# A change to a kernel

A Trainium2 kernel in raw Bass for eight cores. Each change is traced through the code before it is run; then its result is given, and at the end why.

## The inputs

The reference program's inputs, by name, type and shape, before any split over the cores:

~~~text
x: float32 [8, 1024, 128]
adj: int32 [1024, 1024]
L0_gnn_Wq: float32 [128, 128]
L0_gnn_bq: float32 [128]
L0_gnn_Wk: float32 [128, 128]
L0_gnn_bk: float32 [128]
L0_gnn_Wv: float32 [128, 128]
L0_gnn_bv: float32 [128]
L0_gnn_Wo: float32 [128, 128]
L0_gnn_bo: float32 [128]
L0_gnn_gamma: float32 [128]
L0_gnn_beta: float32 [128]
L1_gnn_W: float32 [128, 128]
L1_gnn_a: float32 [256, 1]
L2_gnn_wq: float32 [128, 128]
L2_gnn_bq: float32 [128]
L2_gnn_wk: float32 [128, 128]
L2_gnn_bk: float32 [128]
L2_gnn_wv: float32 [128, 128]
L2_gnn_bv: float32 [128]
L2_gnn_wo: float32 [128, 128]
L2_gnn_bo: float32 [128]
L3_gnn_W: float32 [8, 128, 16]
L3_gnn_a_src: float32 [8, 16]
L3_gnn_a_dst: float32 [8, 16]
L3_gnn_beta_tilde: float32 []
L3_gnn_W_out: float32 [128, 128]
~~~

## The kernel

This version passes the check below. Parts that the changes do not touch are left out, as marked.

~~~python
from contextlib import ExitStack
import numpy as np
import concourse.bass as bass
from concourse import mybir
F32 = mybir.dt.float32
F32R = mybir.dt.float32r
BF16 = mybir.dt.bfloat16
I32 = mybir.dt.int32
ACT = mybir.ActivationFunctionType
ALU = mybir.AluOpType
AX = mybir.AxisListType
P = 128
B, N, D = 8, 1024, 128
T = N // P
HALF = 512
NH = N // HALF
H0, DH0 = 4, 32
H3, DH3 = 8, 16
SLOT3 = 32
SCALE = 1.0 / float(np.sqrt(DH0))
E_HI, E_LO = float(np.exp(10.0)), float(np.exp(-10.0))
BIG = 1e38
FLOOR = -1e30
ALPHA = 0.2
# ... lines 25 to 27 left out
RING = 6
# ... lines 29 to 35 left out
EDGES_EARLY = 5
UNITS2 = T * H0
EARLY_HEADS = 1
WARM = 4
# ... lines 40 to 45 stand in the diff
G0_DONE = 13
FACTORS_SPREAD = (2, 3, 0, 1, 7, 4, 5, 6)
ROW_TILE = 32
FACTORS_KEPT = (3, 7, 2, 6)
# ... lines 50 to 60 left out
WQ, WK, WV, WO = 0, 1, 2, 3
# ... lines 62 to 67 left out
SQUARE = len(MATRICES)
BV0, BO0, GAMMA, BETA, BV2, BO2, A1, _, A3_SRC, A3_DST = range(10)
SIGNALS = (
    "x_in0 x_in1 weights0_in weights_in rows_in x_stored "
    "consts biased "
    "mask0_ready edge_relu amax_t cap_ready mask1_ready "
    "amax_tr amax_row amax_b adjf "
    "beta_e beta_ready wa_ready "
    "g_ready edge_ready maskN_ready v3_zero "
    "dve_link act_link pool_link "
    "k_psum q_psum k0_ready q0_ready k_hi q_hi k_split q_split stack_psum k_stacked q_stacked "
# ... lines 79 to 86 stand in the diff
class Links:
    def __init__(self, eng, sem):
        self.eng, self.sem, self.n = eng, sem, 0
    def __call__(self, ins):
# ... lines 91 to 93 left out
def blocks(ap):
    return ap.rearrange("p (t d) -> p t d", d=P)
def spread(ap, n):
    return ap.unsqueeze(2).broadcast_to((ap.shape[0], ap.shape[1], n))
def repeat(ap, n):
    return ap.unsqueeze(1).broadcast_to((ap.shape[0], n, ap.shape[1]))
def build(nc, a, out):
    with ExitStack() as ctx:
        def sb(name, shape, dt=F32):
            return ctx.enter_context(nc.sbuf_tensor(name, shape, dt))
        def sem(name):
            return ctx.enter_context(nc.semaphore(name))
        edge = sb("edge", [P, T, N])
        mask1 = sb("mask1", [P, T, N], BF16)
        maskB = sb("maskB", [P, T, N], BF16)
        wT = sb("wT", [P, SQUARE, P])
        w1 = sb("w1", [P, P + 1])
        w3 = sb("w3", [P, P + H3])
        w3s = sb("w3s", [P, H3])
        w3w = sb("w3w", [P, 2, P])
# ... lines 114 to 116 left out
        ident = sb("ident", [P, P])
        ones = sb("ones", [P, P])
        beta3 = sb("beta3", [P, 4])
        identB = sb("identB", [P, P], BF16)
        onesB = sb("onesB", [P, 1], BF16)
# ... lines 122 to 126 left out
        xs = sb("xs", [P, N])
        hn = sb("hn", [P, N])
        hT = sb("hT", [P, N])
        vn = sb("vn", [P, N])
        ring = sb("ring", [P, RING, N])
        pair = sb("pair", [P, 2, N])
        tA, tB, tC = (sb(n, [P, N]) for n in ("tA", "tB", "tC"))
        pT = [tA[:], tC[:], xin[:], pair[:, 0, :], pair[:, 1, :], tB[:], hn[:], hT[:]]
        mask_free = maskB[:].rearrange("p t n -> p (t n)").bitcast(F32)
        fac3 = {3: pair[:, 0, :], 7: pair[:, 1, :], 6: xin[:], 2: mask_free[:, 0:N]}
        empty_row = mask_free[0:1, N:2 * N]
        scratch = pair[:, 1, :]
        cn3 = hn[:]
        v3 = sb("v3", [P, T, H3, SLOT3])
# ... lines 141 to 146 stand in the diff
        dm1, c1, d1, rz1 = (small1[:, i, :] for i in range(4))
        v1 = pair[:].rearrange("p a (t c) -> p (a t) c", c=256)
# ... lines 149 to 157 stand in the diff
        dm3, c3, d3, nc3 = (t.rearrange("p (t h) -> p t h", h=H3) for t in (dm3, c3, d3, nc3))
        rz3 = rz3.rearrange("p (g w) -> p g w", g=2)
        with nc.sbuf_tensor("kq0", [P, 2, N], F32) as kq0:
            k0T, q0T = kq0[:, 0, :], kq0[:, 1, :]
        with (nc.sbuf_tensor("parts", [P, 4, N], F32R) as parts,
              nc.sbuf_tensor("stacks", [P, 2 * H0, N], F32R) as stacks):
# ... lines 164 to 169 stand in the diff
        acc = ctx.enter_context(nc.psum_tensor("acc", [P, NH, HALF], F32))
        def slot0(u):
            return (u if u < O0_AT else u + 1) % 3
        slot = [psum[:, i, :] for i in range(3)]
        def cap(u):
            return pair[:, 0, CAPPED.index(u) % 2 * HALF:(CAPPED.index(u) % 2 + 1) * HALF]
        def stack_at(i, h, of_q):
# ... lines 177 to 182 stand in the diff
            if k in by_gpsimd(n):
                return pool_ring3[POOL_ORDER.index((n, k)) % len(pool_ring3)]
            return ring3[VECTOR_ORDER.index((n, k)) % len(ring3)]
        sums3 = acc[:].rearrange("p i c -> p (i c)")
        sums3_nat = [slot[0], slot[1]]
        sums1 = [slot[2].rearrange("p (t c) -> p t c", c=256), acc[:].rearrange("p i (t c) -> p (i t) c", c=256)]
        hx = hn[:]
# ... lines 190 to 192 left out
        S = {name: sem(name) for name in SIGNALS.split()}
# ... lines 194 to 197 left out
        def _(sp):
# ... lines 199 to 201 left out
            sp.dma_start(wT[:, 0:4, :], a["matrices"][:, 0:4, :]).then_inc(S["weights0_in"], 16)
# ... lines 203 to 205 left out
            sp.dma_start(wT[:, 4:SQUARE, :], a["matrices"][:, 4:SQUARE, :]).then_inc(S["weights_in"], 16)
            sp.dma_start(w1[:, 0:P], a["L1_gnn_W"]).then_inc(S["weights_in"], 16)
            sp.dma_start(w3[:, 0:P], a["L3_gnn_W"]).then_inc(S["weights_in"], 16)
            sp.dma_start(beta3[:, 0:1], a["L3_gnn_beta_tilde"].broadcast_to((P, 1))).then_inc(S["weights_in"], 16)
# ... lines 210 to 214 left out
            for i in range(NH):
                cs = slice(i * HALF, (i + 1) * HALF)
                sp.wait_ge(S["x_done"], i + 1)
                sp.dma_start(out[:, cs], xs[:, cs]).then_inc(S["x_stored"], 16)
            sp.wait_ge(S["x_stored"], NH * 16)
        n_weights = 16 * 4
        @block.gpsimd
        def _(pool):
            link = Links(pool, S["pool_link"])
# ... lines 224 to 238 stand in the diff
            link(pool.memset(pick_q[:].bitcast(F32), 0.0))
            pool.tensor_copy(identB[:], ident[:])
            for picked, at in ((pick_k, 1), (pick_k, 3), (pick_q, 2), (pick_q, 3)):
                last = pool.tensor_copy(picked[:, :, at, :], ident[:].rearrange("p (h f) -> p h f", h=H0))
            last.then_inc(S["consts"], 1)
            for i in range(2):
                inverse_deviation(i)
            pool.wait_ge(S["hT_psum"], 2)
# ... lines 247 to 249 left out
            pool.tensor_tensor(blocks(xin[:]), blocks(xin[:]), repeat(rows[:, BETA, :], T),
                               ALU.add).then_inc(S["biased"], 1)
# ... lines 252 to 259 left out
            for m in range(CHUNKS0):
# ... lines 261 to 265 left out
                if m % T and m < CHUNKS0 - 1:
# ... lines 267 to 270 left out
                    pool.tensor_tensor(ctx0[:, half], ctx0[:, half], part0[:, m % 2, :],
                                       ALU.add).then_inc(S["ctx0_added"], 1)
# ... lines 273 to 276 left out
            pool.wait_ge(S["h_ready"], 4)
            for c in range(T):
                if c == 1:
                    for i in range(2):
                        inverse_deviation(i)
                    pool.wait_ge(S["h_ready"], 6)
# ... lines 283 to 297 stand in the diff
                    tile = tile3(n, k)
                    pool.wait_ge(S["t3_ready"], POOL_ORDER.index((n, k)) + 1)
                    pool.tensor_tensor(tile, tile, edge[:, n % T, :], ALU.mult).then_inc(S["p3_pool"], 1)
        @block.tensor
        def _(pe):
            mm = nc.tensor.matmul
            def transpose_blocks(dst, src):
# ... lines 305 to 307 left out
            def transpose_half(dst, src, i):
                for t in range(i * T // 2, (i + 1) * T // 2):
                    last = nc.tensor.transpose(dst[:, t * P:(t + 1) * P], src[:, t * P:(t + 1) * P], ident[:])
                return last
            def keep_clock(dst, products):
                for _ in range(products):
                    mm(dst, ident[:], ident[:], start=True, stop=True)
# ... lines 315 to 320 stand in the diff
                          start=True, stop=True)
            def project_rows(dst, lhs, w, i):
                for t in range(i * T // 2, (i + 1) * T // 2):
                    last = mm(dst[:, t * P:(t + 1) * P], lhs[:, t * P:(t + 1) * P], w, start=True, stop=True)
                return last
# ... lines 326 to 329 left out
            def stack_heads(i, heads=range(H0)):
                cs = slice(i * HALF, (i + 1) * HALF)
                for s in range(2 * heads[0], 2 * heads[-1] + 2):
                    h, of_q = s // 2, s % 2
                    picked, shift = ((pick_k, 1), (pick_q, 2))[of_q]
# ... lines 335 to 340 left out
                    dst = stack_at(i, h, of_q)
                    mm(dst, flat[:, shift * DH0:shift * DH0 + P], parts[:, 0, cs], start=True, stop=False)
                    mm(dst, flat[:, 0:P], parts[:, 1, cs], start=False, stop=True).then_inc(S["stack_psum"], 1)
            def first_projections():
# ... lines 345 to 347 left out
                for i in range(NH):
                    pe.wait_ge(S["hT_ready"], i + 1)
# ... lines 350 to 353 left out
            def queries_keys():
                for i in range(NH):
# ... lines 356 to 358 left out
                    project_T(2, slot[0], wT[:, 4 + WK, :], i).then_inc(S["k_psum"], 1)
# ... lines 360 to 365 left out
            def layer0():
                def scores(n):
# ... lines 368 to 373 left out
                    dst = [slot[slot0(2 * n + h // 2)][:, h % 2 * HALF:(h % 2 + 1) * HALF] for h in range(H0)]
# ... lines 375 to 386 left out
                def values(m):
                    c = m % T
                    pe.wait_ge(S["p0_ready"], 2 * m + 2)
                    if m == 0:
                        pe.wait_ge(S["v_ready"], 1)
                    for k, read, done in ((1, "z0_read", "z0_done"), (0, "ctx0_read", "pv0_done")):
                        if m >= 1:
                            pe.wait_ge(S[read], m)
                        for h in range(H0):
                            lhs = vn[:, c * P + h * DH0:c * P + (h + 1) * DH0] if k == 0 else ones[:, 0:DH0]
                            last = mm(acc[h * DH0:(h + 1) * DH0, k, :], lhs,
                                      ring[:, (2 * m + h // 2) % RING, (h % 2) * HALF:(h % 2 + 1) * HALF],
                                      start=True, stop=True)
                        last.then_inc(S[done], 1)
# ... lines 401 to 414 left out
                late = range(T // 2, T)
# ... lines 416 to 429 left out
            def layer1():
                sums = acc[:].rearrange("p i c -> p (i c)")
                def values(i):
                    for t in range(i * T // 2, (i + 1) * T // 2):
                        last = mm(psum[:, t // 4, t % 4 * 256:t % 4 * 256 + P + 1], hT[:, t * P:(t + 1) * P], w1[:],
                                  start=True, stop=True)
                    return last
                for i in range(2):
                    h_transposed(1, i, sums)
                    if i == 0:
                        pe.wait_ge(S["amax_t"], 1)
                        nc.tensor.transpose(slot[1][0:1, 0:P], amax[:, 0:1], ident[:]).then_inc(S["amax_tr"], 1)
                        pe.wait_ge(S["wa_ready"], 1)
                    project_T(1, sums, wa1[:, 1:2].broadcast_to((P, P)), i).then_inc(S["d1_psum"], 1)
                    project_T(1, slot[2], wa1[:, 0:1].broadcast_to((P, P)), i).then_inc(S["s1_psum"], 1)
                    if i == 0:
                        pe.wait_ge(S["o0_read"], NH)
# ... lines 447 to 467 left out
            def layer2():
                def scores(w):
                    blk, h = w // H0, w % H0
                    if w >= 2:
                        pe.wait_ge(S["nm2_ready"], w - 1)
                    for i in range(NH):
                        cs = slice(i * HALF, (i + 1) * HALF)
                        last = mm(slot[1 - w % 2][:, cs], qs[:, h, blk * P:(blk + 1) * P], ks[:, h, cs],
                                  start=True, stop=True)
                    last.then_inc(S["s2_ready"], 1)
# ... lines 478 to 488 stand in the diff
                    for c in range(part * T // H0, (part + 1) * T // H0):
                        for h in range(H0):
                            last = mm(acc[h * DH0:(h + 1) * DH0, blk // 4, blk % 4 * P:(blk % 4 + 1) * P],
                                      vn[:, c * P + h * DH0:c * P + (h + 1) * DH0],
                                      pT[(H0 * blk + h) % PT_RING][:, c * P:(c + 1) * P],
                                      start=(c == 0), stop=(c == T - 1))
                    if part == H0 - 1:
                        last.then_inc(S["pv2_done"], 1)
                pe.wait_ge(S["k_stacked"], stacked(1, H0 - 1))
# ... lines 498 to 503 stand in the diff
                    if w >= T_LAG:
# ... lines 505 to 548 stand in the diff
                    return mm(dst[i], ident[rs, at:at + 1].broadcast_to((ROW_TILE, P)), tB[rs, cs],
                              start=True, stop=True)
                def row_factors(heads, dsts):
                    for at, (h, dst) in enumerate(zip(heads, dsts)):
                        for i in range(NH):
                            last = row_factor(h, dst, i, (2 * at + i) % 4)
# ... lines 555 to 557 left out
                pe.wait_ge(S["r3_ready"], NH)
# ... lines 559 to 564 left out
                for n in range(CHUNKS3):
# ... lines 566 to 570 left out
                    if n == G0_DONE:
                        pe.wait_ge(S["o3_ready"], 1)
                        pe.wait_ge(S["p3_ready"], VECTOR_ORDER.index((CHUNKS3 - 1, 0)) + 1)
                        transpose_blocks(sums3_nat[0], tA).then_inc(S["on3_psum"], 1)
# ... lines 575 to 612 left out
        def _(act):
            link = Links(act, S["act_link"])
            go = nc.scalar.activation
# ... lines 616 to 620 left out
            def h_transposed(layer, halves=range(2), at=0):
                for i in halves:
                    act.wait_ge(S["hT_psum"], 2 * layer + i + 1)
                    cs = slice(i * HALF, (i + 1) * HALF)
                    src = acc[:, i, :] if layer == 1 else slot[at][:, cs]
                    go(hT[:, cs], src, ACT.Relu, accum_out=hsum[:, i:i + 1]).then_inc(S["hT_ready"], 1)
# ... lines 627 to 645 left out
            def layer0():
# ... lines 647 to 651 left out
                def inverse_sums(m):
                    act.wait_ge(S["z0_done"], m + 1)
                    if m >= 2:
                        act.wait_ge(S["ctx0_read"], m - 1)
                    go(rzs[:, m % 2, :], acc[:, 1, :], ACT.Ln).then_inc(S["z0_read"], 1)
                    act.wait_ge(S["z0_read"], m + 1)
                    go(rzs[:, m % 2, :], rzs[:, m % 2, :], ACT.Exp, scale=-1.0).then_inc(S["rz0_ready"], 1)
# ... lines 659 to 671 left out
            def edge_powers(chunks):
                for c in chunks:
                    act.wait_ge(S["mask1_ready"], c + 1)
                    link(go(edge[:, c, :], edge[:, c, :], ACT.Ln, scale=amax[:, 3:4], bias=amax[:, 4:5]))
                    go(edge[:, c, :], edge[:, c, :], ACT.Exp, scale=beta3[:, 2:3]).then_inc(S["g_ready"], 1)
            def layer1():
                act.wait_ge(S["s1_shifted"], 1)
                go(tB[:, 0:HALF], tA[:, 0:HALF], ACT.Exp, scale=-(1 - ALPHA)).then_inc(S["r1_ready"], 1)
                act.wait_ge(S["dm1_ready"], 1)
                go(c1, dm1, ACT.Exp, scale=1 - ALPHA)
                go(d1, dm1, ACT.Exp, scale=ALPHA).then_inc(S["c1_ready"], 1)
                act.wait_ge(S["s1_shifted"], 2)
                go(tB[:, HALF:N], tA[:, HALF:N], ACT.Exp, scale=-(1 - ALPHA)).then_inc(S["r1_ready"], 1)
                view = psum[:, 0:2, :].rearrange("p s (k c) -> p (s k) c", c=256)
                act.wait_ge(S["c1_ready"], 1)
                for c in range(T):
                    go(v1[:, c, 0:P], view[:, c, 0:P], ACT.Copy, scale=d1[:, c:c + 1]).then_inc(S["v1_ready"], 1)
# ... lines 689 to 691 left out
                def negative(i):
                    cs = slice(i * HALF, (i + 1) * HALF)
                    act.wait_ge(S["neg1_ready"], i + 1)
                    go(tC[:, cs], tC[:, cs], ACT.Exp).then_inc(S["e1_ready"], 1)
# ... lines 696 to 704 left out
            def layer2():
                def weights(w):
                    act.wait_ge(S["nm2_ready"], w + 1)
                    go(ring[:, w % RING, :], ring[:, w % RING, :], ACT.Exp, scale=-1.0,
                       bias=nm2[:, w:w + 1], accum_out=z2[:, w:w + 1]).then_inc(S["p2_ready"], 1)
                def copy_odd(w):
# ... lines 711 to 741 stand in the diff
                accs = acc[:].rearrange("p i c -> p (i c)")
                act.wait_ge(S["nc3_ready"], 1)
                keep_factors(3, accs)
                for n in range(CHUNKS3):
                    g, c = n // T, n % T
                    for k in by_gpsimd(n):
                        h = 4 * g + k
                        before = POOL_ORDER.index((n, k)) - len(pool_ring3)
                        if before >= 0:
                            act.wait_ge(S["pv3_done"], POOL_ORDER[before][0] + 1)
                        act.wait_ge(S["fac3_ready"], FACTORS_KEPT.index(h) + 1)
                        tile = tile3(n, k)
                        link(go(tile, fac3[h], ACT.Relu, bias=nc3[:, c, h:h + 1]))
                        go(tile, tile, ACT.Identity, bias=c3[:, c, h:h + 1]).then_inc(S["t3_ready"], 1)
                    if n == 1:
                        keep_factors(7, accs)
                        act.wait_ge(S["p3_ready"], VECTOR_ORDER.index((1, 2)) + 1)
                        keep_factors(2, slot[2])
                    if n == T:
                        keep_factors(6, slot[2])
                    if n == T + 1:
                        act.wait_ge(S["pv3_done"], T)
                        go(tA[:], sums3, ACT.Copy).then_inc(S["o3_ready"], 1)
                for i in range(2):
                    act.wait_ge(S["pv3_done"], CHUNKS3 + i)
                    cs = slice(i * HALF, (i + 1) * HALF)
                    go(tC[:, cs], sums3[:, cs], ACT.Copy).then_inc(S["o3_ready"], 1)
                for i in range(2):
                    cs = slice(i * HALF, (i + 1) * HALF)
                    act.wait_ge(S["cT3_psum"], i + 1)
                    go(tA[:, cs], slot[2][:, cs], ACT.Copy).then_inc(S["cT3_ready"], 1)
            act.wait_ge(S["x_in1"], 16)
            act.dma_start(rows[:].rearrange("p r c -> p (r c)"),
                          a["rows"].broadcast_to((P, (A3_DST + 1) * P))).then_inc(S["rows_in"], 16)
# ... lines 776 to 783 left out
            h_transposed(1, [0])
            edge_masks(range(4, T))
            h_transposed(1, [1])
            layer1()
# ... lines 788 to 794 stand in the diff
            link = Links(v, S["dve_link"])
            stats, isds = [0], [0]
            def half_blocks(i):
                return range(T) if i is None else range(i * T // 2, (i + 1) * T // 2)
            def block_stats(i, src):
                for t in half_blocks(i):
                    last = v.bn_stats(bnst[:, t, :], src[:, t * P:(t + 1) * P])
                link(last)
            def norm_stats(i, src):
                block_stats(i, src)
                half_stats(i)
            def half_stats(i):
                for t in half_blocks(i):
                    last = v.bn_aggr(mv[:, t, :], bnst[:, t, :])
                last.then_inc(S["var_ready"], 1)
                stats[0] += 1
            def wait_for_rstd():
                isds[0] += 1
                v.wait_ge(S["isd_ready"], isds[0])
            def norm_apply(i, dst, src):
                wait_for_rstd()
                for t in half_blocks(i):
                    bs = slice(t * P, (t + 1) * P)
                    last = v.tensor_scalar(dst[:, bs], src[:, bs], mv[:, t, 0:1], rstd[:, t:t + 1],
                                           ALU.subtract, ALU.mult)
                return last
            def values(k):
                v.wait_ge(S["v_psum"], k + 1)
                if k == 0:
                    v.wait_ge(S["rows_in"], 16)
                v.tensor_tensor(blocks(vn[:]), blocks(acc[:].rearrange("p i c -> p (i c)")),
                                repeat(rows[:, (BV0, BV2)[k], :], T), ALU.add).then_inc(S["v_ready"], 1)
            def layer0_mask(c):
                v.wait_ge(adjT_in[c], 16)
                v.tensor_scalar(maskB[:, c, :], edge[:, c, :].bitcast(I32), 0.0, -BIG, ALU.is_equal,
                                ALU.mult).then_inc(S["mask0_ready"], 1)
# ... lines 831 to 848 left out
            def edges_as_floats(c):
                v.tensor_scalar(edge[:, c, :], edge[:, c, :].bitcast(I32), 0.0, 0.0, ALU.max, ALU.max,
                                accum_out=largest[:, c:c + 1]).then_inc(S["edge_relu"], 1)
# ... lines 852 to 873 left out
            def layer0():
# ... lines 875 to 884 left out
                def scale(m):
# ... lines 886 to 890 left out
                    dst = part0[:, m % 2, :] if m % T else ctx0[:, half]
# ... lines 892 to 959 left out
            def layer1():
                def shift(i):
                    cs = slice(i * HALF, (i + 1) * HALF)
                    v.wait_ge(S["s1_psum"], i + 1)
                    v.tensor_scalar(tA[:, cs], slot[2][:, cs], dmax1[:, 0:1], -100.0, ALU.add,
                                    ALU.max).then_inc(S["s1_shifted"], 1)
# ... lines 966 to 971 left out
                v.tensor_scalar(dm1, view[:, :, P], dmax1[:, 0:1], None, ALU.subtract).then_inc(S["dm1_ready"], 1)
# ... lines 973 to 976 left out
                for c in range(T):
                    v.wait_ge(S["mask1_ready"], c + 1)
                    v.scalar_tensor_tensor(out=tiles1[c], in0=tB[:], scalar=c1[:, c:c + 1],
                                           in1=mask1[:, c, :], op0=ALU.max, op1=ALU.mult).then_inc(S["p1_ready"], 1)
                for i in range(2):
                    cs, ts = slice(i * HALF, (i + 1) * HALF), slice(i * T // 2, (i + 1) * T // 2)
# ... lines 983 to 985 left out
                    v.tensor_scalar(tC[:, cs], tA[:, cs], 0.0, None, ALU.min).then_inc(S["neg1_ready"], 1)
# ... lines 987 to 994 left out
                    norm_apply(i, hx, xs).then_inc(S["h_ready"], 1)
            def layer2():
                def row_max(w):
                    v.wait_ge(S["s2_ready"], w + 1)
                    v.wait_ge(S["maskN_ready"], w // H0 + 1)
                    if w >= RING:
                        v.wait_ge(S["t2_psum"], 2 * (w - RING + 1))
                    v.tensor_tensor_reduce(out=ring[:, w % RING, :], in0=slot[1 - w % 2], in1=maskB[:, w // H0, :],
                                           scale=-SCALE, scalar=-FLOOR, op0=ALU.add, op1=ALU.min,
                                           accum_out=nm2[:, w:w + 1]).then_inc(S["nm2_ready"], 1)
                def copy_even(w):
# ... lines 1006 to 1057 stand in the diff
                v.tensor_scalar(nc3, c3, -1.0, None, ALU.mult).then_inc(S["nc3_ready"], 1)
                v.wait_ge(S["v3_zero"], 1)
                v.tensor_copy(v3[:, :, :, DH3], d3)
                d3w = spread(d3.rearrange("p t h -> p (t h)"), DH3).rearrange("p (t h) f -> p t h f", h=H3)
                v.tensor_tensor(v3[:, :, :, 0:DH3], view[:, :, 0:P].rearrange("p t (h f) -> p t h f", h=H3), d3w,
                                ALU.mult).then_inc(S["v3_ready"], 1)
                def normalise(g, i):
                    ts = half_blocks(i)
# ... lines 1066 to 1068 left out
                    dst = blocks(cn3)[:, ts[0]:ts[-1] + 1, g * 64:g * 64 + 64]
# ... lines 1070 to 1072 left out
                for at, (n, k) in enumerate(VECTOR_ORDER):
# ... lines 1074 to 1077 left out
                    if at >= len(ring3):
                        v.wait_ge(S["pv3_done"], VECTOR_ORDER[at - len(ring3)][0] + 1)
# ... lines 1080 to 1083 left out
                    v.scalar_tensor_tensor(out=tile3(n, k), in0=slot[k], scalar=c3[:, c, h:h + 1],
                                           in1=edge[:, c, :], op0=ALU.max, op1=ALU.mult).then_inc(S["p3_ready"], 1)
# ... lines 1086 to 1141 left out
~~~

## The check

Each version is built for the chip and then run in the instruction-level simulator with its race detector on. The run must end, and the outputs must be finite and agree with the reference within bounds. A version can fail by a data race, a semaphore race, a deadlock, NaN or inf, wrong values, a read of memory that it has not written, or a refusal by the build. The simulator fills memory that was never written with NaN and refuses most reads of bytes that still belong to an earlier tile.

## Change 1, to the kernel above

~~~diff
--- before.py
+++ after.py
@@ -40,6 +40,9 @@
 WARM1 = 9
 COPY_LAG, T_LAG, VALUES_LAG = 2, 1, 1
 PT_RING = 8
+RZ_AT, MULTIPLY_AT, PROJECT_AT, ADD_AT, STATS_AT = 8, 10, 10, 12, 13
+BLOCKS_IN_LOOP = 6
+PIECES3 = (range(0, 4), range(4, 7), range(7, 8))
 CHUNKS3 = H3 * T // 4
 REFILL = 3
 SHARED = (3, 5, 9, 12)
@@ -79,8 +82,8 @@
     "var_ready isd_ready h_ready hT_psum hT_ready v_psum v_ready "
     "s0_ready e0_done p0_ready z0_done pv0_done z0_read rz0_ready ctx0_read ctx0_added o0_psum o0_read "
     "d1_psum s1_psum v1_psum v1_ready z1_ready s1_shifted dm1_ready r1_ready c1_ready p1_ready n1_psum neg1_ready e1_ready "
-    "s2_ready nm2_ready p2_ready t2_psum t2_even t2_odd pv2_done rz2_ready rzT2_psum rzT2_ready ctx2_ready o2_psum "
-    "degree_psum empty_ready "
+    "s2_ready nm2_ready p2_ready t2_psum t2_even t2_odd pv2_done rz2_ready rzT2_psum rzT2_ready ctx2_ready o2_psum o2_read "
+    "degree_ready degree_psum empty_ready hsum_psum "
     "d3_psum s3_psum v3_psum dmax3_ready s3_shifted r3_ready sums3_read dmaxb3_psum dm3_ready c3_ready nc3_ready "
     "r3_psum fac3_ready v3_ready "
     "p3_ready t3_ready p3_pool pv3_done o3_ready on3_psum on3_read cn3_ready cT3_psum cT3_ready o3_psum x_done")
@@ -141,6 +144,7 @@
         bnst = sb("bnst", [P, T, 6])
         mv = sb("mv", [P, T, 2])
         rstd, minus_half = (sb(n, [P, T]) for n in ("rstd", "minus_half"))
+        minus_one = sb("minus_one", [P, H0])
         dmax1 = sb("dmax1", [P, 2])
         small1 = sb("small1", [P, 4, T])
         small2 = sb("small2", [P, 3, UNITS2])
@@ -149,9 +153,9 @@
         tiles1 = [ring[:, i, :] for i in range(RING)] + [xin[:], vn[:]]
         nm2, z2, rz2 = (small2[:, i, :] for i in range(3))
         adj_stage = v3[:].rearrange("p t h f -> p (t h f)").rearrange("p (s n) -> p s n", s=2)
-        dmax3 = sb("dmax3", [P, 2])
+        dmax3 = sb("dmax3", [P, len(PIECES3) + 1])
         diag3 = sb("diag3", [P, H3])
-        hsum = sb("hsum", [P, NH])
+        hsum = sb("hsum", [P, len(PIECES3)])
         dmaxb3 = sb("dmaxb3", [P, H3])
         sv3 = vn[:, 0:H3 * SLOT3]
         dm3, c3, d3, nc3, rz3 = (vn[:, HALF // 2 + i * T * H3:HALF // 2 + (i + 1) * T * H3] for i in range(5))
@@ -164,6 +168,8 @@
             k_parts, q_parts = parts[:, 0:2, :], parts[:, 2:4, :]
             ks, qs = stacks[:, 0:H0, :], stacks[:, H0:2 * H0, :]
         tiles3 = sb("tiles3", [P, 4 + 2 * H0, N])
+        rzw, ctx2, h3, degrees = (tiles3[:, i, :] for i in range(4))
+        degrees = degrees.bitcast(BF16)[:, 0:N]
         ring3 = [ring[:, i, :] for i in range(RING)] + [hT[:], tC[:]] + [tiles3[:, i, :] for i in range(4)]
         pool_ring3 = [tiles3[:, 4 + i, :] for i in range(2 * H0)]
         psum = ctx.enter_context(nc.psum_tensor("psum", [P, 3, N], F32))
@@ -177,6 +183,22 @@
             return slot[(2 + 2 * h + of_q) % 3][:, i * HALF:(i + 1) * HALF]
         def stacked(i, h):
             return i * H0 + h + 1
+        def block_at(b):
+            return slice(b * P, (b + 1) * P)
+        def pieces3(k):
+            return slice(PIECES3[k][0] * P, (PIECES3[k][-1] + 1) * P)
+        def rz2_of(b):
+            return rzw[:, b % 2 * P:(b % 2 + 1) * P]
+        def rzT2_of(b):
+            return rzw[:, HALF + b % 2 * P:HALF + (b % 2 + 1) * P]
+        def rz_at(b):
+            return acc[:, 1 if b < 3 else 0, b % 2 * 2 * P:(b % 2 * 2 + 1) * P]
+        def o2_at(b):
+            return acc[:, 1 if b < 3 else 0, (b % 2 * 2 + 1) * P:(b % 2 * 2 + 2) * P]
+        def transposed_at(w):
+            return slot[2] if w < UNITS2 - 2 else slot[1 - w % 2]
+        def d3_at(k):
+            return acc[:, 1, :] if k == 0 else acc[:, 0, pieces3(k).start - HALF:pieces3(k).stop - HALF]
         def first_at(i, of_q):
             return slot[1 + i][:, of_q * HALF:(of_q + 1) * HALF]
         def tile3(n, k):
@@ -224,15 +246,27 @@
             isds = [0]
             def inverse_deviation(i):
                 ts = slice(i * T // 2, (i + 1) * T // 2)
+                inverse_deviation_of(ts)
+            def inverse_deviation_of(ts):
                 isds[0] += 1
                 pool.wait_ge(S["var_ready"], isds[0])
                 link(pool.tensor_scalar(rstd[:, ts], mv[:, ts, 1], LN_EPS, None, ALU.add))
                 pool.tensor_tensor(rstd[:, ts], rstd[:, ts], minus_half[:, ts],
                                    ALU.pow).then_inc(S["isd_ready"], 1)
+            def inverse_sums2(b):
+                us = slice(b * H0, (b + 1) * H0)
+                pool.wait_ge(S["p2_ready"], (b + 1) * H0)
+                link(pool.tensor_scalar(rz2[:, us], z2[:, us], 1e-30, None, ALU.max))
+                link(pool.tensor_tensor(rz2[:, us], rz2[:, us], minus_one[:], ALU.pow))
+                if b >= 2:
+                    pool.wait_ge(S["rzT2_psum"], b - 1)
+                pool.tensor_copy(rz2_of(b).rearrange("p (h d) -> p h d", d=DH0),
+                                 spread(rz2[:, us], DH0)).then_inc(S["rz2_ready"], 1)
             link(pool.memset(ident[:], 0.0))
             link(pool.affine_select(out=ident[:], in_=ident[:], compare_op=ALU.not_equal, fill=1.0, base=0,
                                     pattern=[[-1, P]], channel_multiplier=1))
             pool.memset(minus_half[:], -0.5)
+            pool.memset(minus_one[:], -1.0)
             pool.memset(ones[:], 1.0)
             pool.memset(onesB[:], 1.0)
             pool.memset(pick_k[:].bitcast(F32), 0.0)
@@ -283,15 +317,33 @@
                 pool.wait_ge(adj_in[c % 2], 16 * (c // 2 + 1))
                 pool.tensor_scalar(maskB[:, c, :], adj_stage[:, c % 2, :].bitcast(I32), 0.0, -BIG, ALU.is_equal,
                                    ALU.mult).then_inc(S["maskN_ready"], 1)
+                if c == 5:
+                    inverse_sums2(0)
             pool.wait_ge(S["maskN_ready"], T)
             pool.memset(v3[:], 0.0).then_inc(S["v3_zero"], 1)
             pool.tensor_tensor(blocks(xs[:]), blocks(xs[:]), repeat(rows[:, BO2, :], T),
                                ALU.add).then_inc(S["biased"], 1)
+            inverse_sums2(1)
             for c in range(T):
                 pool.wait_ge(S["g_ready"], c + 1)
                 pool.tensor_tensor(edge[:, c, :], edge[:, c, :], mask1[:, c, :], ALU.mult).then_inc(S["edge_ready"], 1)
-            for i in range(2):
-                inverse_deviation(i)
+                if c == 2:
+                    inverse_sums2(2)
+                if c == 5:
+                    inverse_sums2(3)
+            for c in range(1, T):
+                into = degrees if c > 1 else mask1[:, 0, :]
+                last = pool.tensor_tensor(degrees, into, mask1[:, c, :], ALU.add)
+                if c < T - 1:
+                    link(last)
+                if c in (1, 4):
+                    inverse_sums2(4 + c // 4)
+            last.then_inc(S["degree_ready"], 1)
+            inverse_sums2(6)
+            inverse_deviation_of(slice(0, BLOCKS_IN_LOOP))
+            inverse_sums2(7)
+            for b in range(BLOCKS_IN_LOOP, T):
+                inverse_deviation_of(slice(b, b + 1))
             pool.wait_ge(S["edge_ready"], T)
             for n in range(CHUNKS3):
                 for k in by_gpsimd(n):
@@ -315,6 +367,11 @@
             def h_transposed(layer, i, dst):
                 pe.wait_ge(S["h_ready"], 2 * layer + i + 1)
                 transpose_half(dst, hx, i).then_inc(S["hT_psum"], 1)
+            def piece_transposed(k):
+                pe.wait_ge(S["h_ready"], 6 + k + 1)
+                for b in PIECES3[k]:
+                    last = nc.tensor.transpose(slot[2][:, block_at(b)], h3[:, block_at(b)], ident[:])
+                last.then_inc(S["hT_psum"], 1)
             def project_T(layer, dst, w, i):
                 pe.wait_ge(S["hT_ready"], 2 * layer + i + 1)
                 return mm(dst[:, i * HALF:(i + 1) * HALF], w, hT[:, i * HALF:(i + 1) * HALF],
@@ -478,11 +535,13 @@
                 def transposed(w):
                     pe.wait_ge(S["p2_ready"], w + 1)
                     for i, copied in enumerate(("t2_even", "t2_odd")):
-                        if w:
+                        if 0 < w < UNITS2 - 2:
                             pe.wait_ge(S[copied], w)
-                        transpose_half(slot[2], ring[:, w % RING, :], i).then_inc(S["t2_psum"], 1)
+                        transpose_half(transposed_at(w), ring[:, w % RING, :], i).then_inc(S["t2_psum"], 1)
                 def values(blk, part):
                     if part == 0:
+                        if blk == T // 2:
+                            pe.wait_ge(S["o2_read"], 3)
                         pe.wait_ge(S["v_ready"], 2)
                         pe.wait_ge(S["t2_even"], H0 * (blk + 1))
                         pe.wait_ge(S["t2_odd"], H0 * (blk + 1))
@@ -498,6 +557,17 @@
                 pe.wait_ge(S["q_stacked"], stacked(1, H0 - 1))
                 scores(0)
                 scores(1)
+                def inverse_sums(b):
+                    pe.wait_ge(S["rz2_ready"], b + 1)
+                    if b >= 2:
+                        pe.wait_ge(S["rzT2_ready"], b - 1)
+                    nc.tensor.transpose(rz_at(b), rz2_of(b), ident[:]).then_inc(S["rzT2_psum"], 1)
+                def project(b):
+                    pe.wait_ge(S["ctx2_ready"], b + 1)
+                    if b >= 2:
+                        pe.wait_ge(S["o2_read"], b - 1)
+                    mm(o2_at(b), ctx2[:, block_at(b)], wT[:, 4 + WO, :],
+                       start=True, stop=True).then_inc(S["o2_psum"], 1)
                 for w in range(UNITS2):
                     if w + 2 < UNITS2:
                         scores(w + 2)
@@ -505,44 +575,63 @@
                         transposed(w - T_LAG)
                     if w >= VALUES_LAG + H0:
                         values((w - VALUES_LAG) // H0 - 1, (w - VALUES_LAG) % H0)
-                for w in range(UNITS2 - T_LAG, UNITS2):
-                    transposed(w)
-                def degrees(i):
-                    for c in range(T):
-                        last = mm(slot[2][0:1, i * HALF:(i + 1) * HALF], onesB[:],
-                                  mask1[:, c, i * HALF:(i + 1) * HALF], start=(c == 0), stop=(c == T - 1))
-                    last.then_inc(S["degree_psum"], 1)
-                for w in range(UNITS2, UNITS2 + VALUES_LAG + H0):
-                    values((w - VALUES_LAG) // H0 - 1, (w - VALUES_LAG) % H0)
-                    if w == UNITS2 + VALUES_LAG + 1:
-                        pe.wait_ge(S["rz2_ready"], 1)
-                        for i in range(2):
-                            transpose_half(slot[0], tA, i).then_inc(S["rzT2_psum"], 1)
-                for i in range(2):
-                    pe.wait_ge(S["ctx2_ready"], i + 1)
-                    project_rows(slot[1], tC, wT[:, 4 + WO, :], i).then_inc(S["o2_psum"], 1)
-                degrees(0)
-                degrees(1)
-                keep_clock(acc[:, 0, 0:P], 10)
+                    for b in range(BLOCKS_IN_LOOP):
+                        if w == H0 * b + RZ_AT:
+                            inverse_sums(b)
+                        if w == H0 * b + PROJECT_AT:
+                            project(b)
+                transposed(UNITS2 - 1)
+                values(T - 2, H0 - 1)
+                inverse_sums(T - 2)
+                values(T - 1, 0)
+                values(T - 1, 1)
+                project(T - 2)
+                values(T - 1, 2)
+                inverse_sums(T - 1)
+                values(T - 1, 3)
             def layer3():
+                def project_piece(dst, w, k):
+                    return mm(dst, w, hT[:, pieces3(k)], start=True, stop=True)
+                def d3(k):
+                    pe.wait_ge(S["hT_ready"], 6 + k + 1)
+                    project_piece(d3_at(k), w3w[:, 0, :], k).then_inc(S["d3_psum"], 1)
+                def s3(k):
+                    project_piece(slot[2][:, pieces3(k)], w3w[:, 1, :], k).then_inc(S["s3_psum"], 1)
+                def v3_rows(blocks):
+                    for b in blocks:
+                        last = mm(psum[:, b // 4, b % 4 * 256:b % 4 * 256 + P + H3], hT[:, block_at(b)], w3[:],
+                                  start=True, stop=True)
+                    return last
+                piece_transposed(0)
+                pe.wait_ge(S["ctx2_ready"], T)
+                pe.wait_ge(S["o2_read"], T - 2)
+                mm(o2_at(T - 1), ctx2[:, block_at(T - 1)], wT[:, 4 + WO, :],
+                   start=True, stop=True).then_inc(S["o2_psum"], 1)
+                d3(0)
+                pe.wait_ge(S["degree_ready"], 1)
                 for i in range(NH):
-                    h_transposed(3, i, slot[0])
-                for i in range(NH):
-                    project_T(3, slot[1], w3w[:, 0, :], i).then_inc(S["d3_psum"], 1)
-                pe.wait_ge(S["empty_ready"], NH)
-                for i in range(NH):
-                    last = project_T(3, slot[2], w3w[:, 1, :], i)
-                last.then_inc(S["s3_psum"], 1)
-                for i in range(NH):
-                    mm(acc[:, 1, 0:P], hsum[:, i:i + 1].broadcast_to((P, P)), w3[:, 0:P],
-                       start=(i == 0), stop=(i == 1))
-                for t in range(T):
-                    if t == T // 2:
-                        pe.wait_ge(S["dmax3_ready"], 1)
-                        mm(acc[:, 0, 0:H3], ones[:], diag3[:], start=True, stop=True).then_inc(S["dmaxb3_psum"], 1)
-                    last = mm(psum[:, t // 4, t % 4 * 256:t % 4 * 256 + P + H3], hT[:, t * P:(t + 1) * P], w3[:],
+                    last = mm(slot[1][0:1, i * HALF:(i + 1) * HALF], onesB[:], degrees[:, i * HALF:(i + 1) * HALF],
                               start=True, stop=True)
-                last.then_inc(S["v3_psum"], 1)
+                last.then_inc(S["degree_psum"], 1)
+                piece_transposed(1)
+                s3(0)
+                v3_rows(range(0, 2))
+                pe.wait_ge(S["o2_read"], T - 1)
+                d3(1)
+                piece_transposed(2)
+                v3_rows(range(2, 4))
+                d3(2)
+                s3(1)
+                s3(2)
+                pe.wait_ge(S["empty_ready"], 1)
+                v3_rows(range(4, 6))
+                pe.wait_ge(S["dmax3_ready"], 1)
+                mm(acc[:, 0, 0:H3], ones[:], diag3[:], start=True, stop=True).then_inc(S["dmaxb3_psum"], 1)
+                v3_rows(range(6, 8)).then_inc(S["v3_psum"], 1)
+                for k in range(len(PIECES3)):
+                    last = mm(acc[:, 1, 0:P], hsum[:, k:k + 1].broadcast_to((P, P)), w3[:, 0:P],
+                              start=(k == 0), stop=(k == len(PIECES3) - 1))
+                last.then_inc(S["hsum_psum"], 1)
                 def row_factor(h, dst, i, group):
                     rs, cs = slice(group * ROW_TILE, (group + 1) * ROW_TILE), slice(i * HALF, (i + 1) * HALF)
                     at = group * ROW_TILE + h
@@ -711,31 +800,40 @@
                     act.wait_ge(S["t2_psum"], 2 * w + 2)
                     if w >= PT_RING:
                         act.wait_ge(S["pv2_done"], (w - PT_RING) // H0 + 1)
-                    go(pT[w % PT_RING][:, HALF:N], slot[2][:, HALF:N], ACT.Copy).then_inc(S["t2_odd"], 1)
+                    go(pT[w % PT_RING][:, HALF:N], transposed_at(w)[:, HALF:N], ACT.Copy).then_inc(S["t2_odd"], 1)
+                def keep_inverse(b):
+                    act.wait_ge(S["rzT2_psum"], b + 1)
+                    if b >= 2:
+                        act.wait_ge(S["ctx2_ready"], b - 1)
+                    go(rzT2_of(b), rz_at(b), ACT.Copy).then_inc(S["rzT2_ready"], 1)
                 for w in range(UNITS2):
-                    if w >= COPY_LAG:
+                    for b in range(BLOCKS_IN_LOOP):
+                        if w == H0 * b + MULTIPLY_AT:
+                            keep_inverse(b)
+                    if COPY_LAG <= w < UNITS2 - 1:
                         copy_odd(w - COPY_LAG)
                     weights(w)
-                for w in range(UNITS2 - COPY_LAG, UNITS2):
+                for w in range(UNITS2 - 1 - COPY_LAG, UNITS2):
                     copy_odd(w)
-                for i in range(2):
-                    cs = slice(i * HALF, (i + 1) * HALF)
-                    act.wait_ge(S["rzT2_psum"], i + 1)
-                    go(tC[:, cs], slot[0][:, cs], ACT.Copy).then_inc(S["rzT2_ready"], 1)
-                act.wait_ge(S["nm2_ready"], UNITS2)
-                for i in range(2):
-                    cs = slice(i * HALF, (i + 1) * HALF)
-                    act.wait_ge(S["degree_psum"], i + 1)
-                    go(empty_row[:, cs], slot[2][0:1, cs], ACT.Relu, scale=-1.0,
-                       bias=1.0).then_inc(S["empty_ready"], 1)
+                for b in range(BLOCKS_IN_LOOP, T):
+                    keep_inverse(b)
             def layer3():
+                for k in range(len(PIECES3)):
+                    act.wait_ge(S["hT_psum"], 6 + k + 1)
+                    go(hT[:, pieces3(k)], slot[2][:, pieces3(k)], ACT.Relu,
+                       accum_out=hsum[:, k:k + 1]).then_inc(S["hT_ready"], 1)
+                    if k == 0:
+                        act.wait_ge(S["nm2_ready"], UNITS2)
+                        act.wait_ge(S["degree_psum"], 1)
+                        go(empty_row, slot[1][0:1, :], ACT.Relu, scale=-1.0, bias=1.0).then_inc(S["empty_ready"], 1)
                 for i in range(2):
                     cs = slice(i * HALF, (i + 1) * HALF)
                     act.wait_ge(S["s3_shifted"], i + 1)
                     go(tB[:, cs], tA[:, cs], ACT.Exp, scale=-(1 - ALPHA)).then_inc(S["r3_ready"], 1)
-                act.wait_ge(S["dm3_ready"], 1)
-                go(c3, dm3, ACT.Exp, scale=1 - ALPHA)
-                go(d3, dm3, ACT.Exp, scale=ALPHA).then_inc(S["c3_ready"], 1)
+                    if i == 0:
+                        act.wait_ge(S["dm3_ready"], 1)
+                        go(c3, dm3, ACT.Exp, scale=1 - ALPHA)
+                        go(d3, dm3, ACT.Exp, scale=ALPHA).then_inc(S["c3_ready"], 1)
                 def keep_factors(h, src):
                     act.wait_ge(S["r3_psum"], FACTORS_SPREAD.index(h) + 1)
                     go(fac3[h], src, ACT.Copy).then_inc(S["fac3_ready"], 1)
@@ -788,7 +886,6 @@
             stacked_keys(1)
             edge_powers(range(T - 1, T))
             layer2()
-            h_transposed(3)
             layer3()
         @block.vector
         def _(v):
@@ -1006,52 +1103,87 @@
                     v.wait_ge(S["t2_psum"], 2 * w + 1)
                     if w >= PT_RING:
                         v.wait_ge(S["pv2_done"], (w - PT_RING) // H0 + 1)
-                    v.tensor_copy(pT[w % PT_RING][:, 0:HALF], slot[2][:, 0:HALF]).then_inc(S["t2_even"], 1)
+                    v.tensor_copy(pT[w % PT_RING][:, 0:HALF], transposed_at(w)[:, 0:HALF]).then_inc(S["t2_even"], 1)
+                def multiply(b):
+                    v.wait_ge(S["rzT2_ready"], b + 1)
+                    v.wait_ge(S["pv2_done"], b + 1)
+                    v.tensor_tensor(ctx2[:, block_at(b)], acc[:, b // 4, b % 4 * P:(b % 4 + 1) * P], rzT2_of(b),
+                                    ALU.mult).then_inc(S["ctx2_ready"], 1)
+                def add(b):
+                    if b == 0:
+                        v.wait_ge(S["biased"], 2)
+                    v.wait_ge(S["o2_psum"], b + 1)
+                    v.tensor_tensor(xs[:, block_at(b)], xs[:, block_at(b)], o2_at(b),
+                                    ALU.add).then_inc(S["o2_read"], 1)
+                def block_variance(b):
+                    v.wait_ge(S["o2_read"], b + 1)
+                    link(v.bn_stats(bnst[:, b, :], xs[:, block_at(b)]))
+                    return v.bn_aggr(mv[:, b, :], bnst[:, b, :])
+                def variance_done(last):
+                    last.then_inc(S["var_ready"], 1)
+                    stats[0] += 1
+                def normalised(b):
+                    return v.tensor_scalar(h3[:, block_at(b)], xs[:, block_at(b)], mv[:, b, 0:1], rstd[:, b:b + 1],
+                                           ALU.subtract, ALU.mult)
                 for w in range(UNITS2):
                     row_max(w)
                     if w >= COPY_LAG:
                         copy_even(w - COPY_LAG)
-                for w in range(UNITS2 - COPY_LAG, UNITS2):
-                    copy_even(w)
-                v.wait_ge(S["p2_ready"], UNITS2)
-                link(v.tensor_scalar(z2, z2, 1e-30, None, ALU.max))
-                link(v.reciprocal(rz2, z2))
-                v.wait_ge(S["pv2_done"], T - 1)
-                v.tensor_copy(tA[:].rearrange("p (w d) -> p w d", d=DH0), spread(rz2, DH0)).then_inc(S["rz2_ready"], 1)
-                for i in range(2):
+                    for b in range(BLOCKS_IN_LOOP):
+                        if w == H0 * b + MULTIPLY_AT:
+                            multiply(b)
+                        if w == H0 * b + ADD_AT:
+                            add(b)
+                        if w == H0 * b + STATS_AT:
+                            block_variance(b)
+                late = BLOCKS_IN_LOOP - 1
+                add(late)
+                variance_done(block_variance(late))
+                copy_even(UNITS2 - 2)
+                copy_even(UNITS2 - 1)
+                wait_for_rstd()
+                for b in range(3):
+                    normalised(b)
+                multiply(T - 2)
+                normalised(3).then_inc(S["h_ready"], 1)
+                normalised(4)
+                add(T - 2)
+                variance_done(block_variance(T - 2))
+                multiply(T - 1)
+                normalised(5)
+                add(T - 1)
+                variance_done(block_variance(T - 1))
+                wait_for_rstd()
+                normalised(T - 2).then_inc(S["h_ready"], 1)
+            def layer3():
+                def largest3(k):
+                    v.wait_ge(S["d3_psum"], k + 1)
+                    return v.tensor_reduce(dmax3[:, k:k + 1], d3_at(k), AX.X, ALU.max)
+                def shift(i):
                     cs = slice(i * HALF, (i + 1) * HALF)
-                    v.wait_ge(S["rzT2_ready"], i + 1)
-                    v.wait_ge(S["pv2_done"], (i + 1) * T // 2)
-                    v.tensor_tensor(tC[:, cs], acc[:, i, :], tC[:, cs], ALU.mult).then_inc(S["ctx2_ready"], 1)
-                v.wait_ge(S["biased"], 2)
-                for i in range(2):
-                    cs = slice(i * HALF, (i + 1) * HALF)
-                    v.wait_ge(S["o2_psum"], i + 1)
-                    link(v.tensor_tensor(xs[:, cs], xs[:, cs], slot[1][:, cs], ALU.add))
-                    norm_stats(i, xs)
-                for i in range(2):
-                    norm_apply(i, hx, xs).then_inc(S["h_ready"], 1)
-            def layer3():
-                for i in range(2):
-                    v.wait_ge(S["d3_psum"], i + 1)
-                    last = v.tensor_reduce(dmax3[:, i:i + 1], slot[1][:, i * HALF:(i + 1) * HALF], AX.X, ALU.max)
-                link(last)
-                link(v.tensor_tensor(dmax3[:, 0:1], dmax3[:, 0:1], dmax3[:, 1:2], ALU.max))
-                v.tensor_scalar(diag3[:], ident[:, 0:H3], dmax3[:, 0:1], None,
+                    v.wait_ge(S["s3_psum"], 1 if i == 0 else len(PIECES3))
+                    v.tensor_scalar(tA[:, cs], slot[2][:, cs], dmax3[:, 3:4], -100.0, ALU.add,
+                                    ALU.max).then_inc(S["s3_shifted"], 1)
+                largest3(0)
+                wait_for_rstd()
+                v.tensor_scalar(h3[:, block_at(T - 1)], xs[:, block_at(T - 1)], mv[:, T - 1, 0:1], rstd[:, T - 1:T],
+                                ALU.subtract, ALU.mult).then_inc(S["h_ready"], 1)
+                sums = sv3.rearrange("p (h f) -> p h f", h=H3)
+                v.tensor_scalar(sums[:, :, DH3], ones[:, 0:H3], float(N), None, ALU.mult)
+                largest3(1)
+                link(largest3(2))
+                link(v.tensor_reduce(dmax3[:, 3:4], dmax3[:, 0:3], AX.X, ALU.max))
+                v.tensor_scalar(diag3[:], ident[:, 0:H3], dmax3[:, 3:4], None,
                                 ALU.mult).then_inc(S["dmax3_ready"], 1)
-                v.wait_ge(S["s3_psum"], 1)
-                for i in range(2):
-                    cs = slice(i * HALF, (i + 1) * HALF)
-                    v.tensor_scalar(tA[:, cs], slot[2][:, cs], dmax3[:, 0:1], -100.0, ALU.add,
-                                    ALU.max).then_inc(S["s3_shifted"], 1)
+                shift(0)
                 v.wait_ge(S["v3_psum"], 1)
                 view = psum[:, 0:2, :].rearrange("p s (k c) -> p (s k) c", c=256)
                 v.wait_ge(S["dmaxb3_psum"], 1)
                 link(v.tensor_copy(dmaxb3[:], acc[:, 0, 0:H3]))
                 v.tensor_tensor(dm3, view[:, :, P:P + H3], repeat(dmaxb3[:], T),
                                 ALU.subtract).then_inc(S["dm3_ready"], 1)
-                sums = sv3.rearrange("p (h f) -> p h f", h=H3)
-                v.tensor_scalar(sums[:, :, DH3], ones[:, 0:H3], float(N), None, ALU.mult)
+                shift(1)
+                v.wait_ge(S["hsum_psum"], 1)
                 v.tensor_copy(sums[:, :, 0:DH3], acc[:, 1, 0:P].rearrange("p (h f) -> p h f",
                               h=H3)).then_inc(S["sums3_read"], 1)
                 v.wait_ge(S["c3_ready"], 1)
~~~

### Trace

1. The diff in order.
   - Constants: loop positions 8/10/10/12/13, `BLOCKS_IN_LOOP` 6, and pieces of 4, 3 and 1 blocks.
   - Semaphores: `o2_read`, `degree_ready`, `hsum_psum`.
   - SBUF: `minus_one`, `dmax3` of 4 columns, `hsum` of 3. Planes 0 to 3 of `tiles3` become `rzw`, `ctx2`, `h3`, `degrees`.
   - Helpers: `rz_at`, `o2_at` and `d3_at` lie in `acc`. `transposed_at` moves units 30 and 31 to slots 1 and 0.
   - Pool: `inverse_sums2(b)` is interleaved, degrees are added in bf16, and layer 3 has three deviation calls.
   - PE: layer 2 projects per block, and layer 3 runs in pieces.
   - ACT: `keep_inverse(b)`, piecewise `hT`, one `empty_row` write, and `c3`/`d3` moved earlier.
   - Vector: `multiply`, `add`, per-block statistics, `h3`, three maxima, split shifts.

2. Who owned `tiles3[0..3]`? `parts` takes 4 planes and `stacks` 8, and both contexts close before the 12-plane `tiles3` is made. The first four planes therefore overlay `parts`, while `ks` and `qs` fall on planes 4 to 11. PE reads `parts` in `stack_heads` and waits for `k_stacked` and `q_stacked` before `scores(0)`. The first new write, `rz2_of(0)`, waits `p2_ready` 4, which follows those scores. `ctx2`, `h3` and `degrees` are written later still. Growth is a few dozen bytes per partition.

3. Pool counts. `inverse_sums2(0)` runs at c = 5 and needs `p2_ready` 4. That needs only mask block 0, so the mask loop is not held in a cycle. Blocks 1, 2, 3 follow. In the degree loop `4 + c // 4` gives 4 at c = 1 and 5 at c = 4, then 6 and 7 come. Reuse of `rz2_of(2)` waits `rzT2_psum` 1, and that of block 7 waits 6. `z2` column 4b+h matches the unit number. The -1 power is of values of at least 1e-30, so it is finite. `minus_one` is set long before use, with a linked memset after it.

4. Degrees: c = 1 writes mask 0 + mask 1, c = 2..7 accumulate, and all but c = 7 are linked. Counts up to 8 are exact in bf16. `last` at c = 7 is still the add, so `degree_ready` belongs to it. One bf16 matmul per half then sums over partitions.

5. PE against the others, block b = 2:
   - PE w = 16 transposes `rz2_of(2)`.
   - ACT w = 18 runs `keep_inverse(2)`.
   - Vector w = 18 multiplies, with `pv2_done` 3 coming from PE w = 16.
   - PE w = 18 projects after `ctx2_ready` 3.
   - Vector w = 20 adds.
   - PE w = 21 enters `values(4, 0)` after `o2_read` 3.

   Before its multiply, vector at w = 18 needs `transposed(16)`, which PE issued at w = 17. No cycle appears. The first trip, b = 0, uses w = 8, 10, 12, 13, and `biased` 2 needs Pool past `p2_ready` 4 only.

6. Do accumulation bits survive? Blocks 0 to 3 accumulate in `acc` bank 0, and b = 0, 1, 2 transposes and projections go to bank 1. `inverse_sums(3)` at w = 20 comes after `values(3, 3)` in the same trip, so bank 0 has no open group. Columns 256:384 there held block 2, already read by `ctx2_ready` 3. `o2_at(3)` covers block 3 and waits `ctx2_ready` 4. From then on bank 1 holds the open groups and bank 0 the short ones, including `inverse_sums(7)` between `values(7, 2)` and `values(7, 3)`. The bits are sound.

7. Units 30 and 31: `transposed(30)` writes slot 1 after `p2_ready` 31, hence after `row_max(30)` read it. `transposed(31)` writes slot 0 after `p2_ready` 32. The dropped `t2_even`/`t2_odd` waits guarded slot 2 only. ACT copies 0 to 28 in the loop and 29, 30, 31 after it. Vector copies 0 to 29, then 30 and 31. Both totals are 32, which `values(7, 0)` requires.

8. The tail as a wait chain. Vector `add(5)` needs `o2_psum` 6 from PE w = 30, then gives `var_ready` 9. Pool has finished `inverse_sums2(6)` (needs `p2_ready` 28) and answers with `isd_ready` 9. Vector then makes `h3` blocks 0 to 2 and `multiply(6)`, which needs `rzT2_ready` 7. ACT gives that after `copy_odd(31)`, itself fed by `transposed(31)`. PE `project(6)` follows. `inverse_sums(7)` needs `rz2_ready` 8, which Pool gives after `isd_ready` 9. `multiply(7)` needs `pv2_done` 8. `add(7)` needs the projection in layer 3, behind `piece_transposed(0)`, whose `h_ready` 7 comes from `normalised(3)`, issued earlier. The chain ends.

9. Counters. Pool's wait for `h_ready` 6 puts layer 3 at 7, 8, 9. The increments are `normalised(3)`, `normalised(6)` and block 7. `var_ready` and `isd_ready` likewise make three steps, and block 6 is normalised after the second and block 7 after the third. `hT_psum` and `hT_ready` also run 7, 8, 9.

10. Layer 3 overlays. `hT` is `pT[7]`, but ACT writes it after `hT_psum` 7, behind `values(7, 3)`; the Trainium skill on TensorE says matmuls complete in program order. `d3_at(0)` fills bank 1 after `ctx2_ready` 8. `d3(1)` takes bank 0 columns 0:384, past reads of `rz_at(7)` and `o2_at(6)`. `d3(2)` takes 384:512 after `hT_ready` 9, hence after `add(7)`. `s3(0)` overwrites slot 2 after `hT_ready` 7. `v3_rows(range(4, 6))` waits `empty_ready`. The `dmaxb3` product waits `dmax3_ready`, the `hsum` products follow, and vector waits `hsum_psum`. `largest3(2)` is linked before the final reduce. ACT's `dm3_ready` wait before the second `r3_ready` needs `v3_psum` and `shift(0)`, neither of which needs `r3_ready`. `empty_row` follows `nm2_ready` 32, so the mask reads are over.

11. Operand legality: `multiply` and `add` each have one PSUM and one SBUF tensor. Pool touches SBUF only. Each new matmul stays within one bank, the widest row output at columns 256:392. Later left-out waits on the reshaped semaphores cannot be checked.

12. Bank sharing. Vector `multiply(0)` reads `acc[:, 0, 0:128]` while PE `values(1, ·)` may write columns 128:256 of that bank. ACT's `rz_at` reads and vector's `o2_at` reads also share a bank. The Trainium skill page on PSUM says two engines in one bank and quadrant collide on the chip even at disjoint columns. No wait orders `multiply(0)` with the first parts of `values(1, ·)`. Whether the detector judges by bank or by bytes does not follow from the code. By bytes, every overlap found in steps 5 to 10 is ordered. This remains the one open hazard.

13. Weighing: counts, lifetimes, accumulation bits and the wait graph all close. The riskiest new access is the bank 0 reuse by `rz_at(3)`, closed in bytes by `pe.wait_ge(S["ctx2_ready"], b + 1)` in `project(2)`. The forecast is a pass, with a bank-conflict report from step 12 as the main alternative.

Verdict before the run: it passes the check (chance of passing: 66 in 100).

### Result

The version failed with a data race.

~~~text
PsumBankConflict: PSUM bank conflict (core 0): DVE READ(acc) and the earlier PE WRITE(acc) both use PSUM bank 6, partitions 0-31, and nothing orders them: the earlier instruction is PE instruction #588 and engine DVE is only synchronized with PE instructions through #579.
Prior Instruction I-1130 :  PE Matmult out=[dt.float32@acc_set+128:[[1024, 32], [1, 128]]] in=[dt.float32@pair_set+1152:[[2048, 128], [1, 128]], dt.float32@vn_set+128:[[1024, 128], [1, 32]]] start_tensor_calc=False stop_tensor_calc=False tile_size=(128, 32) tile_position=(0, 0) 
Current Instruction I-3048 : DVE TensorTensor wait:S[pv2_done]>=1 out=[dt.float32@tiles3_set+1024:[[12288, 128], [1, 128]]] in=[dt.float32@acc_set:[[1024, 128], [1, 128]], dt.float32@tiles3_set+512:[[12288, 128], [1, 128]]] op=AluOpType.mult  update:S[ctx2_ready]++1
~~~

## Trying a fix

Step 12 found it: `multiply(0)` reads bank 6 behind `pv2_done` 1 while `values(1, 0)`, PE #588, writes there; DVE knows PE through #579. Each block needs one bank, alternating, through `add(b)`. `d3(1)` against `add(7)`, and `d3(2)` against `largest3(1)`, repeat the slip.

~~~diff
--- before.py
+++ after.py
@@ -193,11 +193,11 @@
             return rzw[:, HALF + b % 2 * P:HALF + (b % 2 + 1) * P]
         def rz_at(b):
-            return acc[:, 1 if b < 3 else 0, b % 2 * 2 * P:(b % 2 * 2 + 1) * P]
+            return acc[:, b % 2, P:2 * P]
         def o2_at(b):
-            return acc[:, 1 if b < 3 else 0, (b % 2 * 2 + 1) * P:(b % 2 * 2 + 2) * P]
+            return acc[:, b % 2, 2 * P:3 * P]
         def transposed_at(w):
             return slot[2] if w < UNITS2 - 2 else slot[1 - w % 2]
         def d3_at(k):
-            return acc[:, 1, :] if k == 0 else acc[:, 0, pieces3(k).start - HALF:pieces3(k).stop - HALF]
+            return acc[:, 0, :] if k == 0 else acc[:, 1, pieces3(k).start - HALF:pieces3(k).stop - HALF]
         def first_at(i, of_q):
             return slot[1 + i][:, of_q * HALF:(of_q + 1) * HALF]
@@ -541,6 +541,6 @@
                 def values(blk, part):
                     if part == 0:
-                        if blk == T // 2:
-                            pe.wait_ge(S["o2_read"], 3)
+                        if blk >= 2:
+                            pe.wait_ge(S["o2_read"], blk - 1)
                         pe.wait_ge(S["v_ready"], 2)
                         pe.wait_ge(S["t2_even"], H0 * (blk + 1))
@@ -548,5 +548,5 @@
                     for c in range(part * T // H0, (part + 1) * T // H0):
                         for h in range(H0):
-                            last = mm(acc[h * DH0:(h + 1) * DH0, blk // 4, blk % 4 * P:(blk % 4 + 1) * P],
+                            last = mm(acc[h * DH0:(h + 1) * DH0, blk % 2, 0:P],
                                       vn[:, c * P + h * DH0:c * P + (h + 1) * DH0],
                                       pT[(H0 * blk + h) % PT_RING][:, c * P:(c + 1) * P],
@@ -588,6 +588,6 @@
                 project(T - 2)
                 values(T - 1, 2)
+                values(T - 1, 3)
                 inverse_sums(T - 1)
-                values(T - 1, 3)
             def layer3():
                 def project_piece(dst, w, k):
@@ -605,5 +605,5 @@
                 piece_transposed(0)
                 pe.wait_ge(S["ctx2_ready"], T)
-                pe.wait_ge(S["o2_read"], T - 2)
+                pe.wait_ge(S["o2_read"], T - 1)
                 mm(o2_at(T - 1), ctx2[:, block_at(T - 1)], wT[:, 4 + WO, :],
                    start=True, stop=True).then_inc(S["o2_psum"], 1)
@@ -617,5 +617,5 @@
                 s3(0)
                 v3_rows(range(0, 2))
-                pe.wait_ge(S["o2_read"], T - 1)
+                pe.wait_ge(S["o2_read"], T)
                 d3(1)
                 piece_transposed(2)
@@ -1108,5 +1108,5 @@
                     v.wait_ge(S["rzT2_ready"], b + 1)
                     v.wait_ge(S["pv2_done"], b + 1)
-                    v.tensor_tensor(ctx2[:, block_at(b)], acc[:, b // 4, b % 4 * P:(b % 4 + 1) * P], rzT2_of(b),
+                    v.tensor_tensor(ctx2[:, block_at(b)], acc[:, b % 2, 0:P], rzT2_of(b),
                                     ALU.mult).then_inc(S["ctx2_ready"], 1)
                 def add(b):
@@ -1158,5 +1158,5 @@
             def layer3():
                 def largest3(k):
-                    v.wait_ge(S["d3_psum"], k + 1)
+                    v.wait_ge(S["d3_psum"], 1 if k == 0 else len(PIECES3))
                     return v.tensor_reduce(dmax3[:, k:k + 1], d3_at(k), AX.X, ALU.max)
                 def shift(i):
~~~

Block b keeps bank b % 2 for values, transpose and projection, and `values(b + 2, 0)` waits `o2_read` b + 1, so each reader is alone. `add(b)` at w = 4b + 12 precedes PE's w = 4b + 13, so no cycle appears. `inverse_sums(7)` moves behind `values(7, 3)` to spare the open group's bits. In layer 3 the `d3` banks swap, since `o2_at(7)` sits in bank 7. The left-out waits on `sums3_read` and the row factors remain the main risk. Chance of passing: 80 in 100.

The patched version passed the check.

The pass confirms the patched version as a whole on the check; it was not run on a chip, and no hunk was tested alone. The patch cures the fault. `largest3(1)` now gives up its overlap with `d3(2)`; PE could instead wait for a new count from `largest3(1)`. "`d3(1)` against `add(7)`" is false: `h_ready` 8 already follows `add(7)`, so `o2_read` T orders nothing new, nor does `o2_read` T - 1 after `ctx2_ready` T.

## Why change 1 failed

The Trainium skill page on PSUM decides it: accesses by two engines in one bank and quadrant need an order, even at disjoint columns. Before the change the columns per block were the same, but vector read `acc[:, i, :]` only after `pv2_done` (i + 1) * T // 2, when that half's blocks were complete. On the chip, accesses that overlap in time can return wrong data, with status 1004.

The trace in hindsight. Step 12 found the pair and the skill rule, and said that no wait orders them. It then left the verdict to whether "the detector judges by bank or by bytes", and step 13 forecast a pass. The stated chip rule and the check's race detector should have decided it: an unordered PE write and vector read in one bank and quadrant is a conflict whatever the columns.

Step 6 is right about the accumulation bits, but it did not ask which engine reads the bank meanwhile. `inverse_sums(1)` writes `acc` bank 1 at w = 12, and nothing orders it with `add(0)`, which reads `o2_at(0)` in that bank. In the patched version block 1's transpose lies in the other bank from block 0's projection. Step 13 named `rz_at(3)` as the riskiest access, although step 12 had already found an unordered pair.

Step 10 tested `d3_at` by columns only: `d3(1)` and `d3(2)` both write `acc` bank 0. `largest3(1)` reads that bank after `d3_psum` 2, while `d3(2)` waits only for `hT_ready` 9, which does not depend on that read. No run reported this pair. Step 12's "the one open hazard" is therefore false: it names neither this pair nor `inverse_sums(1)` with `add(0)`. In the patched version `largest3(1)` waits for `d3_psum` 3, so both writes are over before it reads.

To carry over. When a reader that used to wait for a whole PSUM bank is split into per-block reads, check that the next block's TensorE writes go to another bank, go to other quadrants, or are ordered with the read: disjoint columns do not separate two engines in one bank and quadrant.
